# A change to a kernel

A Trainium2 kernel in Tile for eight cores. Each change is traced through the code before it is run; then its result is given, and at the end why.

## The inputs

From the reference program:

~~~python
kernel_name = 'mk_seq_postln_d1_jaxref_r8_ed8a14'
~~~

The reference program's inputs, by name, type and shape, before any split over the cores:

~~~text
L0_attn_hidden_states: bfloat16 [2, 1024, 512]
L0_attn_Wq: bfloat16 [4096, 512]
L0_attn_Wk: bfloat16 [1024, 512]
L0_attn_Wv: bfloat16 [1024, 512]
L0_attn_Wo: bfloat16 [512, 4096]
L0_ffn_W_base: bfloat16 [512, 512]
L0_ffn_b_base: bfloat16 [512]
L0_ffn_W_router: bfloat16 [8, 512]
L0_ffn_b_router: bfloat16 [8]
L0_ffn_lora_A: bfloat16 [8, 512, 16]
L0_ffn_lora_B: bfloat16 [8, 16, 512]
~~~

## The kernel

This version passes the check below.

~~~python
import numpy as np
import ml_dtypes
import concourse.tile as tile
from concourse import mybir
from concourse.bass import MemoryType
from concourse.libnrt import ArmIdentity
from concourse.replica_groups import get_dma_mask_from_physical
BF = mybir.dt.bfloat16
F32 = mybir.dt.float32
FH = mybir.dt.float16
ACTF = mybir.ActivationFunctionType
ALU = mybir.AluOpType
AX = mybir.AxisListType
P = 128
S = 1024
E = 512
D = 128
NH = 8
NKV = 2
EPS = 1e-5
MASKED = -3e38
L_TINY, L_LOW, L_HIGH = 1e-36, 1e-30, 1e34
GROUPS = [list(range(8))]
def input_shard_spec():
    g = ("core_b", "hbm")
    return {
        "L0_attn_hidden_states": ("core_a", None, None),
        "L0_attn_Wq": (g, None),
        "L0_attn_Wk": (g, None),
        "L0_attn_Wv": (g, None),
        "L0_attn_Wo": (None, g),
    }
def _segments(t):
    q0 = 4 * t
    qs = range(q0, q0 + 4)
    up = [(q + 1, q) for q in qs if q + 1 <= 7]
    lo = [(q - 1, q) for q in qs if q - 1 >= 0]
    rest = {}
    for kb in range(8):
        rest[kb] = [q for q in qs if abs(q - kb) >= 2]
    full, small = (up, lo) if len(up) == 4 else (lo, up)
    by = {n: [k for k in range(8) if len(rest[k]) == n] for n in (1, 2, 3, 4)}
    one = list(by[1])
    k = one.pop()
    banks = [[(kk, q, 1) for kk, q in small] + [(k, rest[k][0], 1)],
             [(kk, rest[kk][0], 2) for kk in by[2]],
             [(kk, q, 1) for kk, q in full]]
    k3 = by[3][0]
    k1 = one.pop()
    banks.append([(k3, rest[k3][0], 3), (k1, rest[k1][0], 1)])
    for kk in by[4]:
        banks.append([(kk, rest[kk][0], 4)])
    where, out = {}, []
    for i, bank in enumerate(banks):
        c = 512 * i
        pieces = []
        for kk, q, n in bank:
            pieces.append((kk, q, n, c))
            for m in range(n):
                where[(kk, q + m)] = c + 128 * m
            c += 128 * n
        assert c == 512 * (i + 1)
        out.append(pieces)
    fullcols, smallcols = (1024, 512), (0, 384)
    masks = {"up": fullcols if full is up else smallcols, "lo": smallcols if full is up else fullcols}
    return out, where, masks
def _consts():
    f = 1.0 / 10000.0 ** (np.arange(0, D, 2, dtype=np.float32) / D)
    ang = np.arange(S, dtype=np.float32)[None, :] * f[:, None]
    cos = np.concatenate([np.cos(ang), np.cos(ang)], 0)
    sin = np.concatenate([np.sin(ang), -np.sin(ang)], 0)
    ident = np.eye(P, dtype=np.float32)
    sel = np.zeros((P, 4, P), np.float32)
    for r in range(8):
        for a in range(16):
            for j in range(4):
                sel[16 * r + a, j, 64 * (r // 4) + 4 * a + j] = 1.0
    small = np.concatenate([ident, 0.25 * ident, sel.reshape(P, 512)], 1)
    return small.astype(ml_dtypes.bfloat16), np.concatenate([cos, sin], 1).astype(np.float16)
def kernel(tc, ins, outs):
    nc = tc.nc
    out = outs[0]
    X, Wq, Wk, Wv, Wo = (ins["L0_attn_" + n] for n in ("hidden_states", "Wq", "Wk", "Wv", "Wo"))
    Wb, bb, Wr, br, LA, LB = (ins["L0_ffn_" + n] for n in ("W_base", "b_base", "W_router", "b_router", "lora_A", "lora_B"))
    small_np, trig_np = _consts()
    smallD = nc.inline_tensor(small_np, name="small_consts")
    trigD = nc.inline_tensor(trig_np, name="trig_consts")
    from contextlib import ExitStack
    with ExitStack() as st:
        cp = st.enter_context(tc.tile_pool(name="const", bufs=1))
        wp = st.enter_context(tc.tile_pool(name="work", bufs=2))
        pp = st.enter_context(tc.tile_pool(name="probs", bufs=2))
        rp = st.enter_context(tc.tile_pool(name="rope", bufs=3))
        dp = st.enter_context(tc.tile_pool(name="dram", bufs=2, space=MemoryType.DRAM))
        ps_s = st.enter_context(tc.psum_pool(name="ps_s", bufs=2))
        ps_o = st.enter_context(tc.psum_pool(name="ps_o", bufs=2))
        ps_m = st.enter_context(tc.psum_pool(name="ps_m", bufs=2))
        small = cp.tile([P, 768], BF, name="small")
        trig = cp.tile([P, 2, S], FH, name="trig")
        xn = cp.tile([P, 8, E], BF, name="xn")
        wk = cp.tile([P, E], BF, name="wk")
        wv = cp.tile([P, 2, E], BF, name="wv")
        wq = cp.tile([P, E], BF, name="wq")
        wr = cp.tile([8, E], BF, name="wr")
        xr = cp.tile([P, 8, E], BF, name="xr")
        rl = cp.tile([P, 4, 136], BF, name="rl")
        lb = cp.tile([P, E], BF, name="lb")
        bbt = cp.tile([P, E], BF, name="bbt")
        brt = cp.tile([P, 8], BF, name="brt")
        xv = X.rearrange("o (b p) e -> p (o b) e", p=P)
        dma = nc.sync.dma_start
        trv = trigD[:, :].rearrange("p (a s) -> p a s", a=2)
        zq = cp.tile([P, 8, 16, 32], BF, name="zq")
        zo = cp.tile([P, 8, 16, 32], BF, name="zo")
        wbn, zb = xn[:, 0:4, :], xn[:, 4:8, :].rearrange("p n (i c) -> p n i c", c=32)
        wbD = dp.tile([E, E], BF, name="wbD")
        dma(out=small[:, 0:128], in_=smallD[:, 0:128])
        dma(out=xn[:, 0:1, :], in_=xv[:, 0:1, :])
        dma(out=xn[:, 1:2, :], in_=xv[:, 1:2, :])
        dma(out=xn[:, 2:4, :], in_=xv[:, 2:4, :])
        dma(out=wk[:], in_=Wk[0:128, :])
        dma(out=wq[:], in_=Wq[0:128, :])
        dma(out=xn[:, 4:6, :], in_=xv[:, 4:6, :])
        dma(out=xn[:, 6:8, :], in_=xv[:, 6:8, :])
        dma(out=trig[:, :, 0:512], in_=trv[:, :, 0:512])
        dma(out=wv[:], in_=Wv.rearrange("(b p) e -> p b e", p=P))
        dma(out=trig[:, :, 512:1024], in_=trv[:, :, 512:1024])
        def strips(dst, src, n):
            with nc.allow_non_contiguous_dma(reason="64-byte runs, off the critical path"):
                for j in range(4):
                    v = src.rearrange("(i r) (n j c) -> j r n i c", r=32, j=4, c=32)[j]
                    if n is None:
                        dma(out=dst[32 * j:32 * j + 32].rearrange("r (n i) c -> r n i c", n=4), in_=v)
                    else:
                        dma(out=dst[32 * j:32 * j + 32], in_=v[:, n])
        strips(zq[:, 1], Wq[128:256, :], None)
        strips(zq[:, 2], Wq[256:384, :], None)
        strips(zq[:, 0], Wk[128:256, :], None)
        dma(out=small[:, 128:768], in_=smallD[:, 128:768])
        for h in range(3, 8):
            strips(zq[:, h], Wq[128 * h:128 * h + 128, :], None)
        dma(out=wr[:], in_=Wr[:, :])
        dma(out=lb[:], in_=LB.rearrange("e r o -> (e r) o"))
        dma(out=bbt[:], in_=bb.rearrange("(o e) -> o e", o=1).to_broadcast([P, E]))
        dma(out=brt[:], in_=br.rearrange("(o e) -> o e", o=1).to_broadcast([P, 8]))
        with nc.allow_non_contiguous_dma(reason="lora A rows are 32 bytes"):
            for c in range(4):
                dma(out=rl[:, c, 8:136].rearrange("p (e r) -> p e r", e=8),
                    in_=LA[:, 128 * c:128 * (c + 1), :].rearrange("e p r -> p e r"))
        for t in range(2):
            dma(out=xr[:, 4 * t:4 * t + 4, :].rearrange("m j e -> m (j e)"), in_=X[0, 512 * t:512 * t + 512, :].rearrange("(m j) e -> m (j e)", j=4))
        for n in range(4):
            strips(zo[:, n], Wo, n)
        ident, qident = small[:, 0:128], small[:, 128:256]
        esel = [small[:, 256 + 128 * j:384 + 128 * j] for j in range(4)]
        cos, sin = trig[:, 0, :], trig[:, 1, :]
        ones = cp.tile([P, P], BF, name="ones")
        nc.vector.memset(ones[:], 1.0)
        ones32 = cp.tile([P, P], F32, name="ones32")
        nc.vector.memset(ones32[:], 1.0)
        invk = cp.tile([P, 8], F32, name="invk")
        for k in range(8):
            nc.gpsimd.memset(invk[:, k:k + 1], 1.0 / (k + 1))
        eps = cp.tile([P, 1], F32, name="eps")
        nc.vector.memset(eps[:], EPS)
        avg = cp.tile([P, P], BF, name="avg")
        nc.gpsimd.memset(avg[:], 1.0 / E)
        nc.scalar.preload_act_table_set("natural_log_exp_and_others")
        zero8 = cp.tile([P, 8], F32, name="zero8")
        nc.gpsimd.memset(zero8[:], 0.0)
        xT = cp.tile([P, 4, S], BF, name="xT")
        wkT = cp.tile([P, 2, 4, 128], BF, name="wkT")
        wvT = cp.tile([P, 4, 256], BF, name="wvT")
        wqT = cp.tile([P, 8, 4, 128], BF, name="wqT")
        woT = cp.tile([P, 8, E], BF, name="woT")
        wbT = cp.tile([P, 4, E], BF, name="wbT")
        kT = cp.tile([P, 2, S], FH, name="kT")
        vx = cp.tile([P, 8, 2, 130], BF, name="vx")
        nc.gpsimd.memset(vx[:, :, :, 128:129], 1.0)
        def act_copy(dst, src):
            nc.scalar.copy(dst, src)
        def dve_copy(dst, src):
            nc.vector.tensor_copy(dst, src)
        def x_transpose(b, n, copy, pool, tag):
            pt = pool.tile([P, 4, n * 128], BF, tag=tag, name="ptx0")
            for i in range(n):
                for c in range(4):
                    nc.tensor.transpose(pt[:, c, 128 * i:128 * i + 128], xn[:, b + i, 128 * c:128 * c + 128], ident)
            copy(xT[:, :, 128 * b:128 * (b + n)], pt[:])
        def keep_warm(pool, tag, n):
            scratch = pool.tile([P, 128], F32, tag=tag, name="scratch")
            for _ in range(n):
                nc.tensor.matmul(scratch[:], lhsT=ones[:], rhs=ones[:], start=True, stop=True)
        def w_transpose(dst, src, copy, pool=None, tag="m"):
            pt = (pool or ps_m).tile([P, 4, 128], BF, tag=tag, name="ptw")
            for c in range(4):
                nc.tensor.transpose(pt[:, c, :], src[:, 128 * c:128 * c + 128], ident)
            copy(dst, pt[:])
        def wv_transpose():
            pt = ps_m.tile([P, 4, 256], BF, tag="m", name="ptv")
            for b in range(2):
                for c in range(4):
                    nc.tensor.transpose(pt[:, c, 128 * b:128 * b + 128], wv[:, b, 128 * c:128 * c + 128], ident)
            act_copy(wvT[:], pt[:])
        def block_transpose(dst, z):
            nc.vector.transpose(dst, z)
        def rope(dst, src_ps, t0, n, eng=None, late=False):
            raw = rp.tile([P, n], FH, tag="raw", name="raw")
            nc.scalar.copy(raw[:], src_ps)
            def rotate():
                m2 = rp.tile([P, n], FH, tag="m2", name="m2")
                nc.vector.tensor_mul(m2[0:64, :], raw[64:128, :], sin[64:128, t0:t0 + n])
                nc.vector.tensor_mul(m2[64:128, :], raw[0:64, :], sin[0:64, t0:t0 + n])
                m1 = rp.tile([P, n], FH, tag="m1", name="m1")
                (eng or nc.gpsimd).tensor_mul(m1[:], raw[:], cos[:, t0:t0 + n])
                nc.vector.tensor_add(dst, m1[:], m2[:])
            if late:
                return rotate
            rotate()
        def k_proj(kv, t, eng=None, late=False):
            kp = ps_m.tile([P, 512], F32, tag="m", name="kp")
            for c in range(4):
                nc.tensor.matmul(kp[:], lhsT=wkT[:, kv, c, :], rhs=xT[:, c, 512 * t:512 * t + 512], start=c == 0, stop=c == 3)
            return rope(kT[:, kv, 512 * t:512 * t + 512], kp[:], 512 * t, 512, eng, late)
        def v_proj(b, copy):
            vp = ps_o.tile([P, 2, 256], F32, tag="o", name="vp")
            for i in range(2):
                for c in range(4):
                    nc.tensor.matmul(vp[:, i, :], lhsT=xT[:, c, 128 * (b + i):128 * (b + i) + 128], rhs=wvT[:, c, :], start=c == 0, stop=c == 3)
            copy(vx[:, b:b + 2, :, 0:128], vp[:].rearrange("p b (k d) -> p b k d", k=2))
        units = [(t, h) for t in range(2) for h in range(NH)]
        NU = len(units)
        qTs, prs, ons, attnT = {}, {}, {}, {}
        for t in range(2):
            attnT[t] = wp.tile([P, NH, 512], BF, tag="attnT", name="attnT")
        def q_proj(u):
            t, h = units[u]
            qp = ps_m.tile([P, 512], F32, tag="m", name="qp")
            for c in range(4):
                nc.tensor.matmul(qp[:], lhsT=wqT[:, h, c, :], rhs=xT[:, c, 512 * t:512 * t + 512], start=c == 0, stop=c == 3)
            qTs[u] = rp.tile([P, 512], FH, tag="qT", name="qT")
            rope(qTs[u][:], qp[:], 512 * t, 512)
        lall = cp.tile([P, 2, NH, 4], F32, name="lall")
        SCALE = float(1.0 / np.sqrt(D))
        plans = [_segments(t) for t in range(2)]
        nbias = cp.tile([P, 1], F32, name="nbias")
        sq = cp.tile([P, 2], F32, name="sq")
        def stand_in_sums():
            for i, src in enumerate((qTs[0][:, 0:256], kT[:, 0, 0:256])):
                nc.vector.tensor_reduce(sq[:, i:i + 1], src, axis=AX.X, op=ALU.add, apply_absolute_value=True)
        def stand_in():
            sps = ps_m.tile([P, 2], F32, tag="m", name="sps")
            nc.tensor.matmul(sps[:], lhsT=ones32[:], rhs=sq[:], start=True, stop=True)
            sqs = cp.tile([P, 2], F32, name="sqs")
            nc.vector.tensor_copy(sqs[:], sps[:])
            nc.vector.tensor_scalar(nbias[:], sqs[:, 0:1], sqs[:, 1:2], -6.2 * np.pi / 2 / (256.0 * P) ** 2, op0=ALU.mult, op1=ALU.mult)
        sps_tiles = {}
        def s_mm(u, g):
            t, h = units[u]
            banks, where, masks = plans[t]
            if g == 0:
                prs[u] = pp.tile([P, 3584], BF, tag="pr", name="pr")
            bs = banks[2 * g:2 * g + 2]
            sp = ps_s.tile([P, 1024], F32, tag="s", name="sp")
            for pieces in bs:
                for kb, q, n, c in pieces:
                    o = c - 1024 * g
                    nc.tensor.matmul(sp[:, o:o + 128 * n], lhsT=kT[:, h // 4, 128 * kb:128 * kb + 128],
                                     rhs=qTs[u][:, 128 * (q - 4 * t):128 * (q - 4 * t + n)], start=True, stop=True)
            sps_tiles[u, g] = (sp, 512 * len(bs))
        def s_exp(u, g):
            t, h = units[u]
            masks = plans[t][2]
            pr = prs[u]
            sp, w = sps_tiles.pop((u, g))
            nc.scalar.activation(pr[:, 1024 * g:1024 * g + w], sp[:, 0:w], ACTF.Exp, bias=nbias[:], scale=SCALE)
            for kind, sgn in (("up", 1), ("lo", -1)):
                c0, w0 = masks[kind]
                if c0 // 1024 == g:
                    v = pr[:, c0:c0 + w0].rearrange("p (n q) -> p n q", q=128)
                    nc.gpsimd.affine_select(out=v, in_=v, pattern=[[0, w0 // 128], [-sgn, 128]], compare_op=ALU.is_ge, fill=0.0, base=0, channel_multiplier=sgn)
        def s_group(u, g):
            s_mm(u, g)
            s_exp(u, g)
        ops = {}
        def av(u, j):
            t, h = units[u]
            where = plans[t][1]
            if j % 2 == 0:
                ops[u] = ps_o.tile([P, 2, 130], F32, tag="o", name="op")
            if j == 0:
                ons[u] = rp.tile([P, 4, 128], BF, tag="on", name="on")
            op_ = ops[u]
            q = 4 * t + j
            kbs = sorted((kb for kb in range(8) if kb != q), key=lambda kb: (abs(kb - q) == 1, where[(kb, q)]))
            for i, kb in enumerate(kbs):
                c = where[(kb, q)]
                nc.tensor.matmul(op_[:, j % 2, 0:129], lhsT=prs[u][:, c:c + 128], rhs=vx[:, kb, h // 4, 0:129], start=i == 0, stop=i == 6)
            if j % 2:
                l = lall[:, t, h, j - 1:j + 1]
                nc.vector.tensor_scalar(l, op_[:, :, 128], L_TINY, None, op0=ALU.max)
                r = rp.tile([P, 2], F32, tag="r", name="r")
                nc.vector.reciprocal(r[:], l)
                on, src, rb = ons[u][:, j - 1:j + 1, :], op_[:, :, 0:128], r[:].unsqueeze(2)
                if u < NU - 2:
                    on = ons[u][:].rearrange("p j d -> p (j d)").rearrange("p (d j r) -> p j d r", d=4, j=4)[:, j - 1:j + 1]
                    src, rb = src.rearrange("p j (r d) -> p j d r", d=4), rb.unsqueeze(3)
                nc.vector.tensor_tensor(on, src, rb.to_broadcast(list(src.shape)), op=ALU.mult)
        def t_attn(u, j0=0, n=4):
            t, h = units[u]
            if u < NU - 2:
                z = rp.tile([P, 512], BF, tag="z", name="z")
                block_transpose(z[:], ons[u][:].rearrange("p j d -> p (j d)"))
                zd = dp.tile([32, 16, 4, 32], BF, tag="zd", name="zd")
                with nc.allow_non_contiguous_dma(reason="64-byte runs, off the critical path"):
                    for g in range(4):
                        nc.sync.dma_start(out=zd[:, :, g, :], in_=z[32 * g:32 * g + 32, :].rearrange("r (n q) -> r n q", n=16))
                return lambda: nc.sync.dma_start(out=attnT[t][:, h, :], in_=zd[:].rearrange("r (d j) g q -> (r d) (j g q)", d=4))
            pt = ps_m.tile([P, n, 128], BF, tag="m", name="pta")
            for i in range(n):
                nc.tensor.transpose(pt[:, i, :], ons[u][:, j0 + i, :], ident)
            nc.vector.tensor_copy(attnT[t][:, h, 128 * j0:128 * (j0 + n)], pt[:].rearrange("p n q -> p (n q)"))
        recv, ys = {}, {}
        def wo_mm(t, j, yp, hs, first, resid=True):
            if first:
                nc.tensor.matmul(yp, lhsT=qident, rhs=xr[:, 4 * t + j, :], start=True, stop=False)
            for h in hs:
                nc.tensor.matmul(yp, lhsT=attnT[t][:, h, j:512:4], rhs=woT[:, h, :], start=h == 0 and not resid, stop=h == NH - 1)
        def add_residual(t, j, yp):
            nc.vector.scalar_tensor_tensor(ys[t][:, j, :], in0=xr[:, 4 * t + j, :], scalar=0.25, in1=yp, op0=ALU.mult, op1=ALU.add)
        def wo_block(t, j):
            if j == 0:
                ys[t] = wp.tile([P, 4, E], BF, tag="ys", name="ys")
            yp = ps_m.tile([P, E], F32, tag="m", name="yp")
            wo_mm(t, j, yp[:], range(NH), False, False)
            add_residual(t, j, yp[:])
        def exchange(t, pieces=1):
            rc = wp.tile([P, 4, E], BF, tag="recv", name="rc")
            n = 4 // pieces
            parts = [slice(n * i, n * i + n) for i in range(pieces)]
            with tc.collective(replica_groups=GROUPS, shared_outs=[rc[:, p] for p in parts], sems=pieces) as cc:
                incs = [cc.remote_dma_broadcast_einops(rc[:, p], ys[t][:, p], remote_sem=sem, rearrange="R (S a) j e -> S (R a) j e")
                        for sem, p in zip(cc.sems, parts)]
                for sem, inc, p in zip(cc.sems, incs, parts):
                    cc.wait_inc(sem, inc, acquire=[rc[:, p]])
            recv[t] = rc
        def center_base(b):
            wc = wp.tile([P, E], BF, tag="wc", name="wc")
            ws = wp.tile([P, 8], F32, tag="ws", name="ws")
            nc.vector.bn_stats(ws[:, 0:6], wbn[:, b, :])
            nc.vector.bn_aggr(ws[:, 6:8], ws[:, 0:6])
            nc.vector.tensor_scalar(wc[:], wbn[:, b, :], ws[:, 6:7], None, op0=ALU.subtract)
            stores.append(lambda: nc.sync.dma_start(out=wbD[128 * b:128 * b + 128, :], in_=wc[:]))
        def center(w, lo, hi):
            mp = ps_m.tile([P, hi - lo], F32, tag="m", name="mp")
            for c in range(4):
                nc.tensor.matmul(mp[:], lhsT=avg[:], rhs=w[:, c, lo:hi], start=c == 0, stop=c == 3)
            nc.vector.tensor_tensor(w[:, :, lo:hi], w[:, :, lo:hi], mp[:].unsqueeze(1).to_broadcast([P, 4, hi - lo]), op=ALU.subtract)
        def gather_to_root(t, oh):
            ov = out[:, 512 * t:512 * t + 512, :].rearrange("b (s p) e -> b p s e", p=64)
            near = wp.tile([P, 3, 2, 256], BF, tag="near", name="near", bufs=1)
            far = wp.tile([P, 4, 2, 256], BF, tag="far", name="far", bufs=1)
            arms = [ArmIdentity(k, n=128) for k in range(128)]
            with tc.collective(replica_groups=GROUPS, shared_outs=[near[:], far[:]], sems=2, stream=1) as cc:
                for arm in tc.SwitchCoreId([mybir.EngineType.Pool, mybir.EngineType.SP, mybir.EngineType.Activation], n=128):
                    rank = arm.logical % 8
                    chip = {a.logical % 8: a.pa for a in arms if a.logical // 8 == arm.logical // 8}
                    mask = {r: get_dma_mask_from_physical(chip[r].phys, chip[0].phys) for r in range(1, 8)}
                    if rank:
                        for i in range(2):
                            dst, sem = (near[:, rank - 1, i, :], cc.sems[0]) if rank < 4 else (far[:, rank - 4, i, :], cc.sems[1])
                            cc.remote_dma(dst, oh[i][:], remote_sem=sem, pid=chip[0].pnc, routing_id=chip[0].rid, dma_engine_mask=mask[rank])
                        continue
                    queues = (nc.sync, nc.scalar)
                    for i in range(2):
                        queues[i].dma_start(out=ov[:, :, 0, 256 * i:256 * i + 256], in_=oh[i][:])
                    cc.wait_entry_barrier(synchronizes=[near[:], far[:]])
                    for buf, sem, r0, n in ((near, cc.sems[0], 1, 3), (far, cc.sems[1], 4, 4)):
                        cc.wait_inc(sem, 2 * sum(mask[r0 + i].bit_count() for i in range(n)), acquire=[buf[:]])
                        for b in range(2):
                            queues[b].dma_start(out=ov[b, :, r0:r0 + n, :],
                                                in_=buf[64 * b:64 * b + 64, :, :, :].rearrange("p g i e -> p g (i e)"))
        def ffn(t, last=False):
            rc = recv[t]
            halves = ((0, 256), (256, 512)) if last else ((0, 512),)
            hps = [(ps_s if last else ps_m).tile([P, hi - lo], F32, tag="s" if last else "m", name="hp") for lo, hi in halves]
            pt = ps_m.tile([P, 4, 128], F32, tag="m", name="ptx")
            for js in ((0,), (1,), (2,), (3,)) if last else (range(4),):
                for hp, (lo, hi) in zip(hps, halves):
                    for j in js:
                        nc.tensor.matmul(hp[:], lhsT=esel[j], rhs=rc[:, j, lo:hi], start=j == 0, stop=j == 3)
                for c in range(4):
                    for j in js:
                        cols = [v.rearrange("p (b k) -> p b k", b=2)[:, :, j:64:4] for v in (pt[:, c, :], esel[j])]
                        nc.tensor.matmul(cols[0], lhsT=rc[:, j, 128 * c:128 * c + 128], rhs=cols[1], start=True, stop=True)
            stats = wp.tile([P, 2, 6], F32, tag="st", name="stats")
            for i, hp in enumerate(hps):
                nc.vector.bn_stats(stats[:, i, :], hp[:])
            mv = wp.tile([P, 2], F32, tag="mv", name="mv")
            nc.vector.bn_aggr(mv[:], stats[:, 0:len(halves), :])
            hT = wp.tile([P, 4, 128], BF, tag="hT", name="hT")
            nc.scalar.copy(hT[:], pt[:])
            lv = wp.tile([P, 3], F32, tag="lv", name="lv")
            nc.scalar.activation(lv[:, 0:1], mv[:, 1:2], ACTF.Ln, bias=eps[:])
            nc.scalar.activation(lv[:, 1:2], lv[:, 0:1], ACTF.Exp, scale=-0.5)
            if not last:
                hb = wp.tile([P, E], BF, tag="hb", name="hb", bufs=1)
                nc.scalar.copy(hb[:], hps[0][:])
            yield
            bps = []
            def base(stage):
                for i, (lo, hi) in enumerate(halves):
                    if stage == 0:
                        bps.append(ps_o.tile([P, hi - lo], F32, tag="o", name="bp"))
                    bp = bps[i]
                    if stage == 0:
                        for j in range(4 if last else 1):
                            nc.tensor.matmul(bp[:], lhsT=esel[j] if last else ident, rhs=(rc[:, j] if last else hb)[:, lo:hi], start=j == 0, stop=False)
                    if stage == 1 + i or (stage == 1 and not last):
                        for c in range(4):
                            nc.tensor.matmul(bp[:], lhsT=hT[:, c, :], rhs=wbT[:, c, lo:hi], start=False, stop=False)
                    if stage == 3:
                        nc.tensor.matmul(bp[:], lhsT=dstd[:], rhs=bbt[:, lo:hi], start=False, stop=False)
            if last:
                base(0)
            lp = ps_m.tile([P, 8], F32, tag="m", name="lp")
            for c in range(4):
                nc.tensor.matmul(lp[:], lhsT=hT[:, c, :], rhs=rl[:, c, 0:8], start=c == 0, stop=c == 3)
            ap = ps_m.tile([P, 128], F32, tag="m", name="ap")
            for c in range(4):
                nc.tensor.matmul(ap[:], lhsT=rl[:, c, 8:136], rhs=hT[:, c, :], start=c == 0, stop=c == 3)
            if last:
                base(1)
                base(2)
            ah = wp.tile([P, 128], F32, tag="ah", name="ah")
            nc.scalar.copy(ah[:], ap[:])
            nc.scalar.activation(lv[:, 2:3], lv[:, 0:1], ACTF.Exp, scale=0.5)
            dstd = wp.tile([P, P], BF, tag="dstd", name="dstd")
            nc.scalar.activation(dstd[:], ident, ACTF.Copy, scale=lv[:, 2:3])
            lg = wp.tile([P, 8], F32, tag="lg", name="lg")
            nc.vector.scalar_tensor_tensor(lg[:], in0=lp[:], scalar=lv[:, 1:2], in1=brt[:], op0=ALU.mult, op1=ALU.add)
            srt = wp.tile([P, 8], F32, tag="srt", name="srt")
            nc.vector.max(srt[:], lg[:])
            cum = wp.tile([P, 8], F32, tag="cum", name="cum")
            nc.vector.tensor_tensor_scan(cum[:], srt[:], zero8[:], -1.0, op0=ALU.add, op1=ALU.add)
            cnd = wp.tile([P, 8], F32, tag="cnd", name="cnd")
            tau = wp.tile([P, 1], F32, tag="tau", name="tau")
            nc.vector.tensor_tensor_reduce(cnd[:], cum[:], invk[:], 1.0, MASKED, op0=ALU.mult, op1=ALU.max, accum_out=tau[:])
            wt = wp.tile([P, 8, 16], BF, tag="wt", name="wt")
            nc.vector.tensor_scalar(wt[:], lg[:].unsqueeze(2).to_broadcast([P, 8, 16]), tau[:], 0.0, op0=ALU.subtract, op1=ALU.max)
            ev = wp.tile([P, 1], F32, tag="ev", name="ev")
            nc.vector.tensor_scalar(ev[:], mv[:, 1:2], EPS, EPS, op0=ALU.add, op1=ALU.mult)
            yield
            pt2 = ps_m.tile([P, 128], BF, tag="m", name="pt2")
            nc.tensor.transpose(pt2[:], wt[:].rearrange("p e r -> p (e r)"), ident)
            if last:
                base(3)
            hwT = wp.tile([P, 128], BF, tag="hwT", name="hwT")
            nc.vector.tensor_tensor(hwT[:], ah[:], pt2[:], op=ALU.mult)
            yield
            if not last:
                base(0)
                base(1)
                base(3)
            st2 = wp.tile([P, 2, 6], F32, tag="st2", name="st2")
            for i, (lo, hi) in enumerate(halves):
                nc.tensor.matmul(bps[i][:], lhsT=hwT[:], rhs=lb[:, lo:hi], start=False, stop=True)
            for i in range(len(halves)):
                nc.vector.bn_stats(st2[:, i, :], bps[i][:])
            mv2 = wp.tile([P, 2], F32, tag="mv", name="mv2")
            nc.vector.bn_aggr(mv2[:], st2[:, 0:len(halves), :])
            rs = wp.tile([P, 1], F32, tag="rs", name="rs")
            nc.scalar.activation(rs[:], mv2[:, 1:2], ACTF.Ln, bias=ev[:])
            nc.scalar.activation(rs[:], rs[:], ACTF.Exp, scale=-0.5)
            if last:
                nb = wp.tile([P, 1], F32, tag="nb", name="nb")
                oh = [wp.tile([P, 256], BF, tag=f"oh{i}", name="oh") for i in range(2)]
                nc.vector.scalar_tensor_tensor(nb[:], in0=mv2[:, 0:1], scalar=-1.0, in1=rs[:], op0=ALU.mult, op1=ALU.mult)
                nc.vector.tensor_scalar(oh[0][:], bps[0][:], mv2[:, 0:1], rs[:], op0=ALU.subtract, op1=ALU.mult)
                nc.scalar.activation(oh[1][:], bps[1][:], ACTF.Identity, bias=nb[:], scale=rs[:])
                gather_to_root(t, oh)
                return
            o = wp.tile([P, E], BF, tag="ot", name="ot")
            nc.vector.tensor_scalar(o[:], bps[0][:], mv2[:, 0:1], rs[:], op0=ALU.subtract, op1=ALU.mult)
            ev_ = wp.tile([P, 8, E], BF, tag="every", name="every")
            with tc.collective(replica_groups=GROUPS, shared_outs=[ev_[:]], sems=1) as cc:
                (sem,) = cc.sems
                inc = cc.remote_dma_broadcast_einops(ev_[:], o[:], remote_sem=sem, repeat="R p e -> S p R e")
                cc.wait_inc(sem, inc, acquire=[ev_[:]])
            yield
            ov = out[:, 512 * t:512 * t + 512, :].rearrange("b (s p) e -> b p s e", p=64)
            for b in range(2):
                nc.sync.dma_start(out=ov[b], in_=ev_[64 * b:64 * b + 64, :, :])
        flag = cp.tile([P, 1], mybir.dt.int32, name="flag")
        def check_sums():
            lv = lall[:].rearrange("p t h j -> p (t h j)")
            ok = cp.tile([P, 2, 64], F32, name="ok")
            cnt = cp.tile([P, 1], F32, name="cnt")
            cntb = cp.tile([P, 1], BF, name="cntb")
            nc.vector.tensor_scalar(ok[:, 0, :], lv, L_LOW, None, op0=ALU.is_ge)
            nc.vector.scalar_tensor_tensor(ok[:, 1, :], in0=lv, scalar=L_HIGH, in1=ok[:, 0, :], op0=ALU.is_le, op1=ALU.mult, accum_out=cnt[:])
            nc.vector.tensor_copy(cntb[:], cnt[:])
            call = cp.tile([P, 8, 1], BF, name="call")
            with tc.collective(replica_groups=GROUPS, shared_outs=[call[:]], sems=1) as cc:
                (sem,) = cc.sems
                inc = cc.remote_dma_broadcast_einops(call[:], cntb[:], remote_sem=sem, repeat="R p f -> S p R f")
                cc.wait_inc(sem, inc, acquire=[call[:]])
            return call
        def set_flag(call):
            fp = ps_m.tile([P, 8], F32, tag="m", name="fp")
            nc.tensor.matmul(fp[:], lhsT=ones[:], rhs=call[:].rearrange("p r f -> p (r f)"), start=True, stop=True)
            low = cp.tile([P, 1], F32, name="low")
            nc.vector.tensor_reduce(low[:], fp[:], axis=AX.X, op=ALU.min)
            nc.vector.tensor_scalar(flag[:], low[:], 64.0 * P - 0.5, None, op0=ALU.is_lt)
        def true_max_attention(t, h):
            qp = ps_m.tile([P, 512], F32, tag="m", name="qpf")
            for c in range(4):
                nc.tensor.matmul(qp[:], lhsT=wqT[:, h, c, :], rhs=xT[:, c, 512 * t:512 * t + 512], start=c == 0, stop=c == 3)
            qT = rp.tile([P, 512], FH, tag="qT", name="qTf")
            rope(qT[:], qp[:], 512 * t, 512)
            kv = h // 4
            for j in range(4):
                q = 4 * t + j
                sp = ps_s.tile([P, S], F32, tag="s", name="spf")
                for i in range(2):
                    nc.tensor.matmul(sp[:, 512 * i:512 * i + 512], lhsT=qT[:, 128 * j:128 * j + 128], rhs=kT[:, kv, 512 * i:512 * i + 512], start=True, stop=True)
                sc = wp.tile([P, S], F32, tag="scf", name="scf")
                nc.vector.tensor_copy(sc[:], sp[:])
                nc.gpsimd.memset(sc[:, 128 * q:128 * q + 128], MASKED)
                for kb, sgn in ((q - 1, -1), (q + 1, 1)):
                    if 0 <= kb < 8:
                        v = sc[:, 128 * kb:128 * kb + 128]
                        nc.gpsimd.affine_select(out=v, in_=v, pattern=[[sgn, 128]], compare_op=ALU.is_ge, fill=MASKED, base=0, channel_multiplier=-sgn)
                nm = wp.tile([P, 2], F32, tag="nmf", name="nmf")
                nc.vector.reduce_max(nm[:, 0:1], sc[:], axis=AX.X)
                nc.vector.tensor_scalar(nm[:, 1:2], nm[:, 0:1], -SCALE, None, op0=ALU.mult)
                pr = wp.tile([P, S], BF, tag="prf", name="prf")
                ls = wp.tile([P, 2], F32, tag="lsf", name="lsf")
                nc.scalar.activation(pr[:], sc[:], ACTF.Exp, bias=nm[:, 1:2], scale=SCALE, accum_out=ls[:, 0:1])
                nc.vector.reciprocal(ls[:, 1:2], ls[:, 0:1])
                nc.vector.tensor_scalar(pr[:], pr[:], ls[:, 1:2], None, op0=ALU.mult)
                pt = ps_m.tile([P, 8, 128], BF, tag="m", name="ptf")
                for kb in range(8):
                    nc.tensor.transpose(pt[:, kb, :], pr[:, 128 * kb:128 * kb + 128], ident)
                prT = wp.tile([P, 8, 128], BF, tag="prTf", name="prTf")
                nc.vector.tensor_copy(prT[:], pt[:])
                op_ = ps_o.tile([P, 128], F32, tag="o", name="opf")
                for kb in range(8):
                    nc.tensor.matmul(op_[:], lhsT=vx[:, kb, kv, 0:128], rhs=prT[:, kb, :], start=kb == 0, stop=kb == 7)
                nc.vector.tensor_copy(attnT[t][:, h, 128 * j:128 * j + 128], op_[:])
        def fallback():
            for t in range(2):
                for h in range(NH):
                    true_max_attention(t, h)
                for j in range(4):
                    wo_block(t, j)
                exchange(t)
                for _ in ffn(t):
                    pass
        def q_blocks(h):
            block_transpose(wqT[:, h, :, :].rearrange("p c d -> p (c d)"), zq[:, h, :, :].rearrange("p i c -> p (i c)"))
        def weight_blocks(u):
            if u < 5:
                q_blocks(u + 3)
            if 3 <= u <= 6:
                strips(zo[:, u + 1], Wo, u + 1)
            for h in (6, 7) if u == 9 else (u - 3,) if 3 <= u <= 8 else ():
                block_transpose(woT[:, h, :], zo[:, h, :, :].rearrange("p i c -> p (i c)"))
        def base_blocks(*cs):
            for c in cs:
                block_transpose(wbT[:, c, :], zb[:, c, :, :].rearrange("p i c -> p (i c)"))
        def fillers(u):
            out_ = []
            if u == 1:
                out_.append(lambda: k_proj(1, 0))
            if u == 2:
                out_.append(lambda: k_proj(1, 1))
            if u == 7:
                def f2():
                    pr_ = ps_m.tile([P, 4, 8], BF, tag="m", name="pr_")
                    for c in range(4):
                        nc.tensor.transpose(pr_[:, c, :], wr[:, 128 * c:128 * c + 128], ident[0:8, 0:8])
                    nc.vector.tensor_copy(rl[:, :, 0:8], pr_[:])
                out_.append(f2)
            if u == 8:
                out_.append(lambda: center(rl, 0, 136))
            if u == 10 or u == 11:
                out_ += [lambda j=j: wo_block(0, j) for j in (2 * u - 20, 2 * u - 19)]
            if 4 <= u <= 7:
                out_.append(lambda: center_base(u - 4))
            if u == 10 or u == 11:
                out_ += [lambda n=n: strips(zb[:, n], wbD[:], n) for n in (2 * u - 20, 2 * u - 19)]
            if u == 12:
                out_ += [lambda: base_blocks(0, 1), lambda: base_blocks(2, 3)]
            return out_
        with tc.manual_schedule(engines={mybir.EngineType.PE, mybir.EngineType.DVE, mybir.EngineType.SP}):
            keep_warm(ps_o, "o", 22)
            x_transpose(0, 1, act_copy, ps_m, "m")
            x_transpose(1, 1, dve_copy, ps_m, "m")
            x_transpose(2, 2, dve_copy, ps_s, "s")
            w_transpose(wkT[:, 0, :, :], wk[:], act_copy)
            w_transpose(wqT[:, 0, :, :], wq[:], dve_copy)
            rotate = k_proj(0, 0, nc.vector, late=True)
            x_transpose(4, 2, dve_copy, ps_s, "s")
            x_transpose(6, 2, act_copy, ps_s, "s")
            rotate()
            q_proj(0)
            wv_transpose()
            stand_in_sums()
            rotate = k_proj(0, 1, late=True)
            v_proj(0, act_copy)
            s_mm(0, 0)
            q_blocks(1)
            stand_in()
            s_exp(0, 0)
            rotate()
            v_proj(2, act_copy)
            q_proj(1)
            s_group(0, 1)
            q_blocks(2)
            s_group(0, 2)
            v_proj(4, act_copy)
            s_group(0, 3)
            block_transpose(wkT[:, 1, :, :].rearrange("p c d -> p (c d)"), zq[:, 0, :, :].rearrange("p i c -> p (i c)"))
            weight_blocks(0)
            v_proj(6, act_copy)
            q_proj(2)
            nc.sync.dma_start(out=wbn, in_=Wb.rearrange("(b p) e -> p b e", p=P))
            gen, reads, stores = None, [], []
            for u in range(1, NU):
                fl = fillers(u)
                if u >= 2:
                    reads.append(t_attn(u - 2))
                if len(reads) > 1:
                    reads.pop(0)()
                while stores:
                    stores.pop(0)()
                s_group(u, 0)
                if u == 12:
                    exchange(0)
                    gen = ffn(0)
                if u >= 1:
                    av(u - 1, 0)
                s_group(u, 1)
                if u >= 1:
                    av(u - 1, 1)
                if u + 2 < NU:
                    q_proj(u + 2)
                weight_blocks(u)
                if u == 15:
                    next(gen)
                s_group(u, 2)
                for f in fl[:1]:
                    f()
                if u >= 1:
                    av(u - 1, 2)
                s_group(u, 3)
                if u >= 9:
                    reads.pop(0)()
                if u >= 13:
                    next(gen)
                for f in fl[1:]:
                    f()
                if u >= 1:
                    av(u - 1, 3)
            for _ in gen:
                pass
            ys[1] = wp.tile([P, 4, E], BF, tag="ys", name="ys")
            L = NU - 1
            yt = [ps_s.tile([P, E], F32, tag="s", name="ya") for j in range(2)]
            for j in range(2):
                wo_mm(1, j, yt[j][:], range(NH - 3), j % 2, j % 2)
            t_attn(L - 1)
            av(L, 0)
            av(L, 1)
            for j in range(2):
                wo_mm(1, j, yt[j][:], [NH - 3, NH - 2], False)
            yt.append(ps_m.tile([P, E], F32, tag="m", name="yb"))
            wo_mm(1, 2, yt[2][:], range(NH - 1), False, False)
            av(L, 2)
            av(L, 3)
            t_attn(L, 0, 2)
            yt.append(ps_o.tile([P, E], F32, tag="o", name="yc"))
            wo_mm(1, 3, yt[3][:], range(3), True)
            t_attn(L, 2, 2)
            wo_mm(1, 3, yt[3][:], range(3, 5), False)
            for j in range(4):
                wo_mm(1, j, yt[j][:], range(5, NH) if j == 3 else [NH - 1], False)
                if j % 2:
                    act_copy(ys[1][:, j, :], yt[j][:])
                else:
                    add_residual(1, j, yt[j][:])
            exchange(1, 4)
            call = check_sums()
            keep_warm(ps_o, "o", 14)
            gen = ffn(1, last=True)
            next(gen, None)
            next(gen, None)
            next(gen, None)
            for _ in gen:
                pass
            set_flag(call)
        bad = nc.values_load(flag[0:1, 0:1], min_val=0, max_val=1)
        with tc.If(bad != 0):
            fallback()
~~~

## The check

Each version is built for the chip and then run in the instruction-level simulator with its race detector on. The run must end, and the outputs must be finite and agree with the reference within bounds. A version can fail by a data race, a semaphore race, a deadlock, NaN or inf, wrong values, a read of memory that it has not written, or a refusal by the build. The simulator fills memory that was never written with NaN and refuses most reads of bytes that still belong to an earlier tile. Tile gives a tile its slot at its first write; tiles of one tag take their slots in the order in which the code first writes them, while other ready work may be reordered; a deadlock over slots is found when the kernel is built.

## Change 1, to the kernel above

~~~diff
--- before.py
+++ after.py
@@ -345,12 +345,12 @@
                     cc.wait_inc(sem, inc, acquire=[rc[:, p]])
             recv[t] = rc
         def center_base(b):
-            wc = wp.tile([P, E], BF, tag="wc", name="wc")
             ws = wp.tile([P, 8], F32, tag="ws", name="ws")
             nc.vector.bn_stats(ws[:, 0:6], wbn[:, b, :])
             nc.vector.bn_aggr(ws[:, 6:8], ws[:, 0:6])
-            nc.vector.tensor_scalar(wc[:], wbn[:, b, :], ws[:, 6:7], None, op0=ALU.subtract)
-            stores.append(lambda: nc.sync.dma_start(out=wbD[128 * b:128 * b + 128, :], in_=wc[:]))
+            nc.vector.tensor_scalar(wbn[:, b, :], wbn[:, b, :], ws[:, 6:7], None, op0=ALU.subtract)
+            if b == 3:
+                stores.append(lambda: nc.sync.dma_start(out=wbD[:].rearrange("(b p) e -> p b e", p=P), in_=wbn))
         def center(w, lo, hi):
             mp = ps_m.tile([P, hi - lo], F32, tag="m", name="mp")
             for c in range(4):
@@ -586,10 +586,10 @@
                 out_.append(lambda: center(rl, 0, 136))
             if u == 10 or u == 11:
                 out_ += [lambda j=j: wo_block(0, j) for j in (2 * u - 20, 2 * u - 19)]
-            if 4 <= u <= 7:
-                out_.append(lambda: center_base(u - 4))
-            if u == 10 or u == 11:
-                out_ += [lambda n=n: strips(zb[:, n], wbD[:], n) for n in (2 * u - 20, 2 * u - 19)]
+            if u == 10:
+                out_ += [lambda b=b: center_base(b) for b in range(4)]
+            if u == 11:
+                out_ += [lambda n=n: strips(zb[:, n], wbD[:], n) for n in range(4)]
             if u == 12:
                 out_ += [lambda: base_blocks(0, 1), lambda: base_blocks(2, 3)]
             return out_
~~~

### Trace

1. The hunks, in order.
   - `center_base`: the staging tile `wc` (pool `work`, tag `wc`, [128, 512] BF) is gone. The subtraction now writes `wbn[:, b, :]` in place, where `wbn` is `xn[:, 0:4, :]`. Four stores of 128 rows into `wbD` become one store, appended only at `b == 3`, whose source is all of `wbn`.
   - `fillers`: the four `center_base` calls move from u = 4..7 to u = 10. The four `strips` from `wbD` into `zb` move from u = 10 and 11 (two each) to u = 11 alone.
   - Tag `ws` stays. No PSUM bank, explicit semaphore or index of another tile is altered.

2. Does the in-place op have a legal and correct form? `nc.vector.tensor_scalar(wbn[:, b, :], wbn[:, b, :], ws[:, 6:7], None, op0=ALU.subtract)` reads BF [128, 512] in SBUF and writes the identical range. The scalar is the same fp32 [P, 1] pointer as before.
   The Trainium skill warns, on the VectorE page, that a single-source op in a 2-port mode splits its operand in half, and that an output which partially overlaps its input then goes wrong. Here the overlap is total with shift 0. Port 0 reads and writes elements 0..255, port 1 reads and writes 256..511, and neither half touches the other's elements. Each element is read before its own result is written, so the values equal those `wc` used to hold, also rounded to BF.

3. Do the statistics see uncentred data? For each b the order is `bn_stats(ws[:, 0:6], wbn[:, b, :])`, `bn_aggr(ws[:, 6:8], ...)`, then the subtract. DVE is in the list of `manual_schedule`, so it keeps code order, and Tile adds the read-after-write waits between `ws` and its readers and the write-after-read wait on `wbn`. Block b touches only row block b, so b = 1 does not read what b = 0 changed. Each b is centred exactly once: u = 10 occurs once, and the defaults in `lambda b=b: center_base(b)` bind 0, 1, 2, 3.

4. Does `wbn` hold Wb at that time? `nc.sync.dma_start(out=wbn, in_=Wb.rearrange("(b p) e -> p b e", p=P))` is issued before the loop over u, after all `x_transpose` calls that read `xn`. Nothing else writes `xn[:, 0:4]` afterwards: the strips go to `zb`, which is `xn[:, 4:8]`, elements 2048..4095 of each partition's row. The later centring at u = 10 leaves more time for the load, and the tile dependency orders it in any case.

5. Is the store appended before it is drained, and drained before the strips?
   - At u = 10, `fl` is wo_block(0,0), wo_block(0,1), center_base(0), (1), (2), (3). `for f in fl[:1]` runs the first; `for f in fl[1:]` runs the other five after `s_group(u, 3)`. At b = 3 `stores` gets one entry.
   - At u = 11, `while stores: stores.pop(0)()` runs near the top and issues the store on SP.
   - At u = 11, `fl` is wo_block(0,2), wo_block(0,3), then strips n = 0..3, and the strips run in `fl[1:]`.
   So the trace order is centre, store, read. For u = 1..9 and u = 12..15 the list is empty at the drain. The lambda no longer captures a per-call tile and `wbn` is never rebound.

6. Does the one store fill all of `wbD`? `wbD[:].rearrange("(b p) e -> p b e", p=P)` has shape [128, 4, 512] from [512, 512], equal to `wbn`. Row 128*b + p receives partition p of block b, the mapping the four old slices had. The SBUF side keeps partitions in dim 0, as the DMA rules need. All 512 rows are written, so each strip, which takes `v[:, n]` of `(i r) (n j c) -> j r n i c` over all 16 values of i, finds written DRAM bytes.

7. Is the DRAM round trip ordered? Issue order on the SP queue would not suffice: the DMA page of the Trainium skill states that a reader must wait on the earlier DMA's completion semaphore. `wbD` comes from `dp.tile`, a Tile-tracked tile, and both sides access it through that tile, so Tile emits that wait. The store's own wait on the four DVE subtracts comes the same way through `xn`. No manual semaphore was removed with `wc`.

8. Could the new waits on SP form a cycle? SP at u = 11 holds t_attn(9)'s stores, the drain of `wbD`, the read of `zd` at `reads.pop(0)()`, then 16 strip DMAs. The `wbD` store waits only for DVE work traced at u = 10. The strips wait only for that store. At u = 12 DVE's `base_blocks` wait for the strips, all earlier in the trace. `exchange(0)` at u = 12 needs `ys[0]` from wo_block(0, 3) at u = 11, also earlier. Every edge points backwards, so there is only lost time, not a cycle.

9. Is `zb` complete when transposed? `base_blocks(0, 1)` and `(2, 3)` run at u = 12, after strips 0..3 at u = 11, so all four blocks have their writer first. `wbT` is first read in `base(1)` of `ffn(0)`. The generator is advanced at u = 13, u = 14 and twice at u = 15; `base(1)` sits after its third yield, so the fourth advance, at the end of u = 15, reads `wbT` three iterations after it was written.

10. Slots and space. `ws` has two slots and four users at u = 10; each `ws` is released by its own subtract, before the third one's first write is needed on the same ordered engine. Removing `wc` gives back 2 × 1024 bytes per partition. The PSUM tag `m` sequence at u = 10 and 11 is unchanged, since `center_base` and `strips` use no PSUM.

11. Do the added DVE neighbours hurt? Twelve more ops lie between wo_block(0,1)'s `add_residual` and av(9, 3)'s normalisation. They delay `on` but share no operand with it. The matmuls of av(9, 3) wait for nothing in them beyond ordinary slot release.

12. Weighing. No fault stands. The riskiest new access is the strips' read of `wbD` just after one late store; it is closed by `while stores: stores.pop(0)()` preceding `fl[1:]` at u = 11, with Tile tracking `wbD`. The in-place subtract is closed by its identical ranges. The forecast is that this version passes, perhaps somewhat slower around u = 11 and 12.

Verdict before the run: it passes the check (chance of passing: 93 in 100).

### Result

The version passed the check.

## Why change 1 passed

A near version deadlocked:

~~~text
concourse.bass_interp.DeadlockException: Deadlock detected!
Tile wc_1420 (needed by I-1424, InstTensorScalarPtr from kernel.py::352) is waiting for a slot of tag 'wc' (without tag= or offset=, a tile's tag is its name) of pool 'work' (bufs=2); all of that tag's slots are held by wc_1410, wc_1415.
Tile op_1519 (needed by I-1520, InstMatmult from kernel.py::298) is waiting for a slot of tag 'o' of pool 'ps_o' (bufs=2); all of that tag's slots are held by op_1388, op_1462.
If the tiles on a line above must be live at the same time, raise bufs= for their tag or give some of them another tag.
[cut]
~~~

From that version to this one:

~~~diff
--- before.py
+++ after.py
@@ -346,10 +346,10 @@
             recv[t] = rc
         def center_base(b):
-            wc = wp.tile([P, E], BF, tag="wc", name="wc")
             ws = wp.tile([P, 8], F32, tag="ws", name="ws")
             nc.vector.bn_stats(ws[:, 0:6], wbn[:, b, :])
             nc.vector.bn_aggr(ws[:, 6:8], ws[:, 0:6])
-            nc.vector.tensor_scalar(wc[:], wbn[:, b, :], ws[:, 6:7], None, op0=ALU.subtract)
-            stores.append(lambda: nc.sync.dma_start(out=wbD[128 * b:128 * b + 128, :], in_=wc[:]))
+            nc.vector.tensor_scalar(wbn[:, b, :], wbn[:, b, :], ws[:, 6:7], None, op0=ALU.subtract)
+            if b == 3:
+                stores.append(lambda: nc.sync.dma_start(out=wbD[:].rearrange("(b p) e -> p b e", p=P), in_=wbn))
         def center(w, lo, hi):
             mp = ps_m.tile([P, hi - lo], F32, tag="m", name="mp")
~~~

With all four `center_base` calls at u = 10, the place to break is a tile released only by a store that is issued at u = 11. The line that keeps it right is the in-place subtract into `wbn[:, b, :]`: it needs no `wc` slot.

The near version's message names the pair: `wc_1420` waits for tag `wc` (bufs=2), held by `wc_1410` and `wc_1415`. Each `wc` is freed only after its store, and `stores.pop(0)()` comes at the top of u = 11. There SP first issues the `zd` stores of `t_attn(9)`, fed by a DVE transpose of `ons[9]` that follows `av(9, 3)`. DVE and SP keep code order under `manual_schedule`, so the third subtract waits for a store that waits behind work later on DVE. The part of the message printed above does not show that SP link; it is read from the code. The `op_1519` line is likely a consequence.

Before change 1 there was one `center_base` per iteration, u = 4 to 7, drained in the next, so two slots sufficed. The rule, from the message and code: a tag cannot be written beyond `bufs` while every release waits behind work that comes after the blocked write on an engine that keeps code order. The near version yields no program for a chip.

The trace in hindsight. Step 8 comes nearest to the deciding point, but rests on a false phrase. "The `wbD` store waits only for DVE work traced at u = 10": on SP the store also follows the `zd` stores of `t_attn(9)`, whose transpose is traced on DVE at u = 11. "The strips wait only for that store": on SP they also follow `reads.pop(0)()`, the read of `zd`. No cycle results here, since the DVE subtracts wait for no store. Step 10 counts the freed `wc` bytes and the `ws` slots but never says that four `wc` tiles at u = 10 would exceed two slots. The run settles the doubts about the in-place subtract and the `wbD` round trip in the simulator; on the chip, not run.

To carry over. When calls that each take a slot are gathered into one iteration while their releasing DMA is deferred to the next, count the slots against the calls, and trace what stands before that DMA on its in-order queue.
